# A change to a kernel

A Trainium2 kernel in raw Bass. Each change is traced through the code before it is run; then its result is given, and at the end why.

## The inputs

From the reference program:

~~~python
kernel_name = 'mk_conv_seq_d1_conv_nhwc512_r2_ec8667'
_drawn_inputs = setup_inputs
def setup_inputs(seed: int=0):
    np.random.seed(seed)
    _w = jnp.asarray
    def _rec_inputs():
        import jax
        import jax.numpy as jnp
        _gk = jax.random.key(seed)
        x = -0.000125 + 0.9999 * jax.random.normal(jax.random.fold_in(_gk, 1), (16, 32, 32, 256), jnp.float32)
        return x
    x = _rec_inputs()
    def _L0_conv_setup():
        import jax, jax.numpy as jnp
        import numpy as np
        C = 256
        def _maxpool2x2(x):
            B, H, W, Cc = x.shape
            return x.reshape(B, H // 2, 2, W // 2, 2, Cc).max(axis=(2, 4))
        key = jax.random.key(seed)
        ks = jax.random.split(key, 6)
        x = jax.random.normal(ks[0], (16, 32, 32, C), dtype=jnp.float32)
        s = lambda k, i, o: jax.random.normal(k, (i, o), dtype=jnp.float32) / np.sqrt(i)
        W_theta = s(ks[1], C, C // 8)
        W_phi = s(ks[2], C, C // 8)
        W_g = s(ks[3], C, C // 2)
        W_o = s(ks[4], C // 2, C)
        gamma = jnp.float32(0.7)
        return {'x': x, 'W_theta': W_theta, 'W_phi': W_phi, 'W_g': W_g, 'W_o': W_o, 'gamma': gamma}
    _L0_conv_all = _L0_conv_setup()
    _L0_conv_in = {k: v for k, v in _L0_conv_all.items() if k in ('W_theta', 'W_phi', 'W_g', 'W_o', 'gamma')}
    del _L0_conv_all
    return {'x': x, 'L0_conv_W_theta': _L0_conv_in['W_theta'], 'L0_conv_W_phi': _L0_conv_in['W_phi'], 'L0_conv_W_g': _L0_conv_in['W_g'], 'L0_conv_W_o': _L0_conv_in['W_o'], 'L0_conv_gamma': _L0_conv_in['gamma']}
def setup_inputs(seed=0):
    import zlib
    import numpy as np
    out = dict(_drawn_inputs(seed))
    spreads = {}
    factors = {}
    for name, (base, spread) in spreads.items():
        noise = np.random.default_rng([zlib.crc32(name.encode()), seed]).standard_normal(out[name].shape)
        drawn = base * np.exp(spread * noise) if base else spread * noise
        out[name] = jnp.asarray(drawn.astype(out[name].dtype))
    for name, factor in factors.items():
        out[name] = (out[name] * factor).astype(out[name].dtype)
    return out
~~~

## The kernel

This version passes the check below.

~~~python
import concourse.bass as bass
from concourse import mybir
from contextlib import ExitStack
B, H, W, C = 16, 32, 32, 256
P = 128
DK = C // 8
DV = C // 2
Q = H * W
NK = Q // 4
WIN = 4
TILES = Q // P
CC = C // P
KC = NK // P
HALF = Q // 2
HT = TILES // 2
THETA = 3 * DK
STACK = THETA + 2
GW = C + 2
PROJ = P + DV
WARM = 8
def nonlocal_block(nc, xt, xn, w_proj, w_out, out):
    f32, f32r = mybir.dt.float32, mybir.dt.float32r
    ALU = mybir.AluOpType
    ACT = mybir.ActivationFunctionType
    AX = mybir.AxisListType
    ctx = ExitStack()
    with ctx:
        def sb(name, shape, dt=f32):
            return ctx.enter_context(nc.sbuf_tensor(name, shape, dt))
        def bank(name):
            return ctx.enter_context(nc.psum_tensor(name, [P, HALF], f32))
        def sem(name):
            return ctx.enter_context(nc.semaphore(name))
        ident = sb("ident", [P, P])
        w_sb = sb("w_sb", [P, CC, PROJ])
        w_hi, w_lo = sb("w_hi", [P, CC, PROJ], f32r), sb("w_lo", [P, CC, PROJ], f32r)
        wo_sb, w_og = sb("wo_sb", [P, C + 1]), sb("w_og", [P, C])
        wo_hi, wo_lo = sb("wo_hi", [P, C], f32r), sb("wo_lo", [P, C], f32r)
        x_t = sb("x_t", [P, 2, 2, CC, HALF])
        x_hi, x_lo = sb("x_hi", [P, 2, 2, CC, HALF], f32r), sb("x_lo", [P, 2, 2, CC, HALF], f32r)
        x_n = sb("x_n", [P, 2, 2, HT, C])
        y_sb = sb("y_sb", [P, 2, HT, C])
        theta = sb("theta", [P, 3, Q], f32r)
        phi = sb("phi", [P, 3, NK], f32r)
        g_max = sb("g_max", [P, NK])
        g_hi, g_lo = sb("g_hi", [P, NK], f32r), sb("g_lo", [P, NK], f32r)
        G_hi, G_lo = sb("G_hi", [P, 3, KC, GW], f32r), sb("G_lo", [P, 3, KC, GW], f32r)
        neg_parts = sb("neg_parts", [P, P])
        neg_hi, neg_lo = sb("neg_hi", [TILES, P], f32r), sb("neg_lo", [TILES, P], f32r)
        e_sb = sb("e_sb", [P, 4, HALF])
        e_hi, e_lo = sb("e_hi", [P, 2, 4, HALF], f32r), sb("e_lo", [P, 2, 4, HALF], f32r)
        r_sum = sb("r_sum", [P, TILES])
        proj = [bank("proj0"), bank("proj1")]
        score = [bank("score0"), bank("score1")]
        shift = [bank("shift0"), bank("shift1")]
        outb = [bank("out0"), bank("out1")]
        neg_bank = score[1]
        phi_max = outb[1][THETA:P, 0:NK]
        LAST = B - 1
        def value_bank(i, h):
            return shift[h] if i < 2 else proj[h]
        def mix_bank(i):
            return outb[0] if i < 2 else proj[0] if i == LAST else score[0]
        def out_bank(i, t):
            if i >= LAST - 1:
                return (outb[0], outb[1], shift[0], shift[1])[t % 4]
            if i == LAST - 2:
                return (outb[0], outb[1], proj[0])[t % 3]
            return shift[t - 2] if t in (2, 3) else outb[t % 2]
        def shift_bank(i, n):
            if i == LAST:
                return (score[0], score[1], proj[1], score[0])[n]
            return shift[n % 2]
        w_in, wo_in, warm_ready = sem("w_in"), sem("wo_in"), sem("warm_ready")
        x0_in = sem("x0_in")
        xt_in = [[sem(f"xt_in{s}{h}") for h in range(2)] for s in range(2)]
        xn_in = [[sem(f"xn_in{s}{h}") for h in range(2)] for s in range(2)]
        neg_in = [sem(f"neg_in{s}") for s in range(3)]
        y_out = [sem(f"y_out{h}") for h in range(2)]
        fixed_ready, ident_zero, ident_ready = sem("fixed_ready"), sem("ident_zero"), sem("ident_ready")
        w_hi_ready, w_lo_ready = sem("w_hi_ready"), sem("w_lo_ready")
        wog_ready, wo_hi_ready, wo_lo_ready = sem("wog_ready"), sem("wo_hi_ready"), sem("wo_lo_ready")
        x0_hi_ready = [sem(f"x0_hi_ready{c}") for c in range(CC)]
        x0_lo_ready = sem("x0_lo_ready")
        x_hi_ready, x_lo_ready = sem("x_hi_ready"), sem("x_lo_ready")
        tp_ready, g_ready = sem("tp_ready"), sem("g_ready")
        theta_hi_ready, theta_lo_ready = sem("theta_hi_ready"), sem("theta_lo_ready")
        phi_pooled, phi_hi_ready, phi_lo_ready = sem("phi_pooled"), sem("phi_hi_ready"), sem("phi_lo_ready")
        g_pooled, g_hi_ready, g_lo_ready = sem("g_pooled"), sem("g_hi_ready"), sem("g_lo_ready")
        G_ready, G_hi_ready, G_lo_ready = sem("G_ready"), sem("G_hi_ready"), sem("G_lo_ready")
        score_ready, max_ready = sem("score_ready"), sem("max_ready")
        neg_hi_ready, neg_lo_ready = sem("neg_hi_ready"), sem("neg_lo_ready")
        neg_turned = sem("neg_turned")
        shifted_ready, e_ready, e_lo_ready = sem("shifted_ready"), sem("e_ready"), sem("e_lo_ready")
        out_ready, r_ready, y_ready = sem("out_ready"), sem("r_ready"), sem("y_ready")
        block = ctx.enter_context(nc.Block())
        def loads(i):
            return 16 * (i // 2 + 1)
        def loads_t(i, h):
            return loads(i) - 16 if i % 2 == 0 and h == 0 else loads(i)
        def neg_loads(i):
            return 32 * (i // 3 + 1)
        def max_row(i, r):
            return theta[THETA + r:THETA + r + 1, i % 3, :].bitcast(f32).rearrange("r (t n) -> r t n", t=TILES)
        def real(i):
            return 0 <= i < B
        @block.sync
        def _(sp):
            def load_t(i, h):
                if i >= 2:
                    sp.wait_ge(x_lo_ready, 2 * (i - 2) + h + 1)
                sp.dma_start(x_t[:, i % 2, h], xt[i, h]).then_inc(xt_in[i % 2][h], 16)
            def load_n(i, h):
                if i >= 2:
                    sp.wait_ge(y_ready, TILES * (i - 2) + HT * h + HT)
                sp.dma_start(x_n[:, i % 2, h], xn[i, h]).then_inc(xn_in[i % 2][h], 16)
            def max_into_stack(i):
                sp.wait_ge(neg_lo_ready, i + 1)
                sp.dma_start(max_row(i, 1), neg_lo[:, :].bitcast(f32)).then_inc(neg_in[i % 3], 16)
            def store(i, h):
                sp.wait_ge(y_ready, TILES * i + HT * h + HT)
                sp.dma_start(out[i, h], y_sb[:, h]).then_inc(y_out[h], 16)
            sp.dma_start(w_sb[:, :, :], w_proj).then_inc(w_in, 16)
            sp.dma_start(x_t[:, 0, 0], xt[0, 0]).then_inc(x0_in, 16)
            load_t(0, 1)
            sp.dma_start(wo_sb[:, :], w_out).then_inc(wo_in, 16)
            for i in (1, 2):
                for h in range(2):
                    load_t(i, h)
            for h in range(2):
                load_n(0, h)
            for h in range(2):
                load_t(3, h)
            max_into_stack(0)
            for s in range(2, LAST):
                a, b, d = s, s - 1, s - 2
                max_into_stack(b)
                for h in range(2):
                    if a + 2 < B:
                        load_t(a + 2, h)
                store(d, 0)
                for h in range(2):
                    load_n(b, h)
                store(d, 1)
            max_into_stack(LAST - 1)
            for h in range(2):
                load_n(LAST - 1, h)
            store(LAST - 2, 0)
            load_n(LAST, 0)
            max_into_stack(LAST)
            store(LAST - 2, 1)
            load_n(LAST, 1)
            store(LAST - 1, 0)
            store(LAST - 1, 1)
            store(LAST, 0)
            sp.wait_ge(y_ready, TILES * LAST + 6)
            sp.dma_start(out[LAST, 1, :, 0:2, :], y_sb[:, 1, 0:2, :]).then_inc(y_out[1], 16)
            sp.wait_ge(y_ready, TILES * LAST + 8)
            sp.dma_start(out[LAST, 1, :, 3:4, :], y_sb[:, 1, 3:4, :]).then_inc(y_out[1], 16)
            sp.wait_ge(y_out[0], 16 * B)
            sp.wait_ge(y_out[1], 16 * (B + 2))
        @block.tensor
        def _(pe):
            def first_project():
                for n, c in ((0, 0), (1, 0), (0, 1), (1, 1), (2, 1), (2, 0)):
                    if n == 0:
                        pe.wait_ge(x0_hi_ready[c], 1)
                        pe.wait_ge(w_hi_ready, 1)
                    elif n == 1:
                        pe.wait_ge(w_lo_ready, 1)
                    else:
                        pe.wait_ge(x0_lo_ready, 2 - c)
                    w, x = ((w_hi, x_hi), (w_lo, x_hi), (w_hi, x_lo))[n]
                    last = nc.tensor.matmul(proj[0][:, :], w[:, c, 0:P], x[:, 0, 0, c, :],
                                            start=(n == 0 and c == 0), stop=(n == 2 and c == 0))
                last.then_inc(tp_ready, 1)
            def project(i, h, cols, bank_, done):
                for c in range(CC):
                    for n, (w, x) in enumerate(((w_hi, x_hi), (w_lo, x_hi), (w_hi, x_lo))):
                        last = nc.tensor.matmul(bank_[:, :], w[:, c, cols:cols + P], x[:, i % 2, h, c, :],
                                                start=(c == 0 and n == 0), stop=(c == CC - 1 and n == 2))
                last.then_inc(done, 1)
            def theta_phi(i, h):
                if i in (1, 2):
                    pe.wait_ge(theta_lo_ready, 2 * (i - 1) + h + 1)
                    pe.wait_ge(phi_pooled, 2 * (i - 1) + h + 1)
                elif i > 2:
                    pe.wait_ge(g_pooled, 2 * (i - 1) + h + 1)
                if i == 0:
                    pe.wait_ge(x0_lo_ready, CC + 1)
                else:
                    pe.wait_ge(x_lo_ready, 2 * i + h + 1)
                project(i, h, 0, proj[h], tp_ready)
            def values(i, h):
                if i == 1:
                    pe.wait_ge(g_pooled, h + 1)
                elif i > 1:
                    pe.wait_ge(theta_lo_ready, 2 * i + h + 1)
                    pe.wait_ge(phi_pooled, 2 * i + h + 1)
                project(i, h, P, value_bank(i, h), g_ready)
            def scores(i, n):
                if n == 0:
                    pe.wait_ge(theta_lo_ready, 2 * i + 2)
                    pe.wait_ge(phi_lo_ready, i + 1)
                    if i == 1 or i == LAST:
                        pe.wait_ge(max_ready, 4 * (i - 1) + 3)
                    elif i > 1:
                        pe.wait_ge(G_lo_ready, i + 1)
                elif n == 1:
                    if i > 0:
                        pe.wait_ge(neg_lo_ready, i)
                else:
                    pe.wait_ge(max_ready, 4 * i + n - 1)
                for k in range(2):
                    t = 2 * n + k
                    last = nc.tensor.matmul(score[n % 2][:, NK * k:NK * (k + 1)],
                                            theta[0:THETA, i % 3, P * t:P * (t + 1)], phi[0:THETA, i % 3, :],
                                            start=(k == 0), stop=True, skip_group_check=True)
                last.then_inc(score_ready, 1)
            def turn_max(i):
                if i == 0:
                    pe.wait_ge(ident_ready, 1)
                    pe.wait_ge(fixed_ready, 4)
                pe.wait_ge(max_ready, 4 * i + 4)
                nc.tensor.transpose(neg_bank[:, 0:P], neg_parts[:, :], ident[:, :]).then_inc(neg_turned, 1)
            def mix(i):
                if i == 0:
                    pe.wait_ge(wo_lo_ready, 1)
                elif i == 1:
                    pe.wait_ge(G_lo_ready, 1)
                elif i == LAST:
                    pe.wait_ge(y_ready, TILES * (i - 2) + 6)
                else:
                    pe.wait_ge(max_ready, 4 * (i - 1) + 3)
                pe.wait_ge(g_hi_ready, i + 1)
                pe.wait_ge(g_lo_ready, i + 1)
                n = 0
                for k in range(KC):
                    cells = slice(P * k, P * (k + 1))
                    for g, w in ((g_hi, wo_hi), (g_hi, wo_lo), (g_lo, wo_hi)):
                        last = nc.tensor.matmul(mix_bank(i)[:, C * k:C * (k + 1)], g[:, cells], w[:, :],
                                                start=(n == 0), stop=(n % 3 == 2), skip_group_check=True)
                        n += 1
                last.then_inc(G_ready, 1)
            def shifted(i, n):
                h, k = divmod(n, KC)
                if n == 0:
                    pe.wait_ge(neg_in[i % 3], neg_loads(i))
                if i == LAST:
                    if n == 0:
                        pe.wait_ge(max_ready, 4 * i + 3)
                    elif n == 1:
                        pe.wait_ge(neg_lo_ready, i + 1)
                    elif n == 2:
                        pe.wait_ge(g_pooled, 2 * i + 2)
                    else:
                        pe.wait_ge(e_ready, 4 * i + 1)
                elif n >= 2:
                    pe.wait_ge(e_ready, 4 * i + n - 1)
                elif i == LAST - 1:
                    pe.wait_ge(e_ready, 4 * (i - 1) + n + 3)
                elif i > 0:
                    pe.wait_ge(y_ready, TILES * (i - 1) + 2 + n + 1)
                else:
                    pe.wait_ge(g_pooled, 2 + n + 1)
                nc.tensor.matmul(shift_bank(i, n)[:, :], phi[0:STACK, i % 3, P * k:P * (k + 1)],
                                 theta[0:STACK, i % 3, HALF * h:HALF * (h + 1)],
                                 start=True, stop=True).then_inc(shifted_ready, 1)
            def output(i, t):
                h, w = divmod(t, HT)
                if t == 0:
                    pe.wait_ge(G_lo_ready, max(i + 1, 2))
                if t == 1 and real(i + 2):
                    pe.wait_ge(phi_lo_ready, i + 3)
                if i == LAST:
                    pe.wait_ge(y_ready, TILES * i + t - 4 + 1)
                elif t < 2:
                    if i > 0:
                        pe.wait_ge(y_ready, TILES * (i - 1) + 6 + t + 1)
                elif i == LAST - 2 and t == 2:
                    pe.wait_ge(g_pooled, 2 * LAST + 1)
                elif i == LAST - 2:
                    pe.wait_ge(y_ready, TILES * i + t - 3 + 1)
                elif t < 4:
                    pe.wait_ge(e_ready, 4 * i + t + 1)
                elif i == LAST - 1:
                    pe.wait_ge(y_ready, TILES * i + t - 4 + 1)
                else:
                    pe.wait_ge(y_ready, TILES * i + (t - 4 if t < 6 else t - 2) + 1)
                cells = slice(P * w, P * (w + 1))
                n = 0
                for k in range(KC):
                    if w == 0:
                        pe.wait_ge(e_ready, 4 * i + KC * h + k + 1)
                    for e, G in ((e_hi, G_hi), (e_hi, G_lo), (e_lo, G_hi)):
                        if w == 0 and e is e_lo:
                            pe.wait_ge(e_lo_ready, 4 * i + KC * h + k + 1)
                        last = nc.tensor.matmul(out_bank(i, t)[:, 0:GW], e[:, i % 2, KC * h + k, cells], G[:, i % 3, k, :],
                                                start=(n == 0), stop=(n == 3 * KC - 1))
                        n += 1
                last.then_inc(out_ready, 1)
            def outputs(i, ts):
                for t in ts:
                    output(i, t)
            pe.wait_ge(warm_ready, 1)
            for n in range(WARM):
                nc.tensor.matmul(score[0][:, :], e_lo[:, 1, 3, 0:P], e_lo[:, 1, 3, :], start=True, stop=True)
            first_project()
            values(0, 0)
            theta_phi(0, 1)
            values(0, 1)
            theta_phi(1, 0)
            scores(0, 0)
            scores(0, 1)
            values(1, 0)
            scores(0, 2)
            scores(0, 3)
            theta_phi(1, 1)
            turn_max(0)
            values(1, 1)
            mix(0)
            theta_phi(2, 0)
            shifted(0, 0)
            scores(1, 0)
            shifted(0, 1)
            theta_phi(2, 1)
            mix(1)
            scores(1, 1)
            shifted(0, 2)
            values(2, 0)
            scores(1, 2)
            shifted(0, 3)
            values(2, 1)
            scores(1, 3)
            for s in range(2, B):
                a, b, d = s, s - 1, s - 2
                if s > 2:
                    for h in range(2):
                        theta_phi(a, h)
                        scores(b, h)
                        shifted(d, 2 + h)
                    for h in range(2):
                        values(a, h)
                        scores(b, 2 + h)
                if a < LAST:
                    outputs(d, (0, 1, 2))
                    turn_max(b)
                    outputs(d, (3, 4))
                    mix(a)
                    output(d, 5)
                    shifted(b, 0)
                    shifted(b, 1)
                    outputs(d, (6, 7))
            outputs(LAST - 2, (0, 1))
            turn_max(LAST - 1)
            scores(LAST, 0)
            outputs(LAST - 2, (2, 3))
            scores(LAST, 1)
            output(LAST - 2, 4)
            shifted(LAST - 1, 0)
            shifted(LAST - 1, 1)
            output(LAST - 2, 5)
            scores(LAST, 2)
            shifted(LAST - 1, 2)
            scores(LAST, 3)
            outputs(LAST - 2, (6, 7))
            shifted(LAST - 1, 3)
            turn_max(LAST)
            outputs(LAST - 1, (0, 1, 2, 3))
            shifted(LAST, 0)
            shifted(LAST, 1)
            shifted(LAST, 2)
            mix(LAST)
            output(LAST - 1, 4)
            shifted(LAST, 3)
            outputs(LAST - 1, (5, 6, 7))
            outputs(LAST, range(TILES))
        @block.scalar
        def _(act):
            def x_high(i, h):
                act.wait_ge(xt_in[i % 2][h], loads_t(i, h))
                if i >= 2:
                    act.wait_ge(g_ready, 2 * (i - 2) + h + 1)
                nc.scalar.copy(x_hi[:, i % 2, h], x_t[:, i % 2, h]).then_inc(x_hi_ready, 1)
            def first_x_high(c):
                act.wait_ge(x0_in, 16)
                nc.scalar.copy(x_hi[:, 0, 0, c, :], x_t[:, 0, 0, c, :]).then_inc(x0_hi_ready[c], 1)
            def theta_high(i, h):
                act.wait_ge(tp_ready, 2 * i + h + 1)
                nc.scalar.copy(theta[0:THETA, i % 3, HALF * h:HALF * (h + 1)],
                               proj[h][0:THETA, :]).then_inc(theta_hi_ready, 1)
            def phi_high(i):
                act.wait_ge(phi_pooled, 2 * i + 2)
                nc.scalar.copy(phi[0:DK, i % 3, :], phi_max)
                nc.scalar.copy(phi[DK:2 * DK, i % 3, :], phi_max).then_inc(phi_hi_ready, 1)
            def g_high(i):
                act.wait_ge(g_pooled, 2 * i + 2)
                if i > 0:
                    act.wait_ge(G_ready, i)
                nc.scalar.copy(g_hi[:, :], g_max[:, :]).then_inc(g_hi_ready, 1)
            def neg_high(i):
                act.wait_ge(neg_turned, i + 1)
                if i > 0:
                    act.wait_ge(neg_in[(i - 1) % 3], neg_loads(i - 1))
                nc.scalar.copy(neg_hi[:, :], neg_bank[0:TILES, 0:P]).then_inc(neg_hi_ready, 1)
                act.wait_ge(neg_hi_ready, i + 1)
                act.dma_start(max_row(i, 0), neg_hi[:, :].bitcast(f32)).then_inc(neg_in[i % 3], 16)
            def G_high(i):
                act.wait_ge(G_ready, i + 1)
                nc.scalar.copy(G_hi[:, i % 3, :, 0:C],
                               mix_bank(i)[:, :].rearrange("p (k c) -> p k c", k=KC)).then_inc(G_hi_ready, 1)
            def exps(i, n):
                h = n // KC
                act.wait_ge(shifted_ready, 4 * i + n + 1)
                if i >= 2:
                    act.wait_ge(out_ready, TILES * (i - 2) + HT * h + HT)
                nc.scalar.activation(e_hi[:, i % 2, n, :], shift_bank(i, n)[:, :], ACT.Exp)
                if i > 0:
                    act.wait_ge(e_lo_ready, 4 * (i - 1) + n + 1)
                nc.scalar.activation(e_sb[:, n, :], shift_bank(i, n)[:, :], ACT.Exp).then_inc(e_ready, 1)
            first_x_high(0)
            x_high(0, 1)
            theta_high(0, 0)
            x_high(1, 0)
            act.wait_ge(wog_ready, 1)
            nc.scalar.copy(wo_hi[:, :], w_og[:, :]).then_inc(wo_hi_ready, 1)
            x_high(1, 1)
            theta_high(0, 1)
            phi_high(0)
            x_high(2, 0)
            theta_high(1, 0)
            g_high(0)
            x_high(2, 1)
            theta_high(1, 1)
            neg_high(0)
            phi_high(1)
            G_high(0)
            g_high(1)
            theta_high(2, 0)
            exps(0, 0)
            exps(0, 1)
            theta_high(2, 1)
            G_high(1)
            phi_high(2)
            exps(0, 2)
            exps(0, 3)
            for s in range(2, B):
                a, b, d = s, s - 1, s - 2
                if s > 2:
                    for h in range(2):
                        theta_high(a, h)
                        exps(d, 2 + h)
                    phi_high(a)
                if a < LAST:
                    x_high(a + 1, 0)
                    x_high(a + 1, 1)
                if a < LAST:
                    g_high(a)
                neg_high(b)
                if a < LAST:
                    G_high(a)
                exps(b, 0)
                exps(b, 1)
            exps(LAST - 1, 2)
            neg_high(LAST)
            exps(LAST - 1, 3)
            g_high(LAST)
            exps(LAST, 0)
            exps(LAST, 1)
            G_high(LAST)
            exps(LAST, 2)
            exps(LAST, 3)
            act.wait_ge(y_ready, TILES * LAST + 7)
            act.dma_start(out[LAST, 1, :, 2:3, :], y_sb[:, 1, 2:3, :]).then_inc(y_out[1], 16)
        @block.gpsimd
        def _(pool):
            nc.gpsimd.memset(e_lo[:, 1, 3, :].bitcast(f32), 0.0).then_inc(warm_ready, 1)
            nc.gpsimd.memset(ident[:, :], 0.0).then_inc(ident_zero, 1)
            pool.wait_ge(ident_zero, 1)
            nc.gpsimd.affine_select(out=ident[:, :], in_=ident[:, :], compare_op=ALU.not_equal, fill=1.0,
                                    base=0, pattern=[[-1, P]], channel_multiplier=1).then_inc(ident_ready, 1)
            def x_low(i, h):
                pool.wait_ge(x_hi_ready, 2 * i + h)
                nc.gpsimd.tensor_tensor(x_lo[:, i % 2, h], x_t[:, i % 2, h], x_hi[:, i % 2, h].bitcast(f32),
                                        ALU.subtract).then_inc(x_lo_ready, 1)
            def e_low(i, n):
                pool.wait_ge(e_ready, 4 * i + n + 1)
                nc.gpsimd.tensor_tensor(e_lo[:, i % 2, n, :], e_sb[:, n, :], e_hi[:, i % 2, n, :].bitcast(f32),
                                        ALU.subtract).then_inc(e_lo_ready, 1)
            def g_low(i):
                pool.wait_ge(g_hi_ready, i + 1)
                nc.gpsimd.tensor_tensor(g_lo[:, :], g_max[:, :], g_hi[:, :].bitcast(f32),
                                        ALU.subtract).then_inc(g_lo_ready, 1)
            pool.wait_ge(wo_in, 16)
            nc.gpsimd.tensor_scalar(w_og[:, :], wo_sb[:, 0:C], wo_sb[:, C:C + 1], None, ALU.mult).then_inc(wog_ready, 1)
            pool.wait_ge(x0_lo_ready, CC + 1)
            nc.gpsimd.sem_inc(x_lo_ready, 2)
            x_low(1, 0)
            x_low(1, 1)
            pool.wait_ge(wo_hi_ready, 1)
            nc.gpsimd.tensor_tensor(wo_lo[:, :], w_og[:, :], wo_hi[:, :].bitcast(f32),
                                    ALU.subtract).then_inc(wo_lo_ready, 1)
            x_low(2, 0)
            g_low(0)
            x_low(2, 1)
            g_low(1)
            e_low(0, 0)
            e_low(0, 1)
            for s in range(2, B):
                a, b, d = s, s - 1, s - 2
                e_low(d, 2)
                e_low(d, 3)
                if a < LAST:
                    x_low(a + 1, 0)
                    g_low(a)
                    x_low(a + 1, 1)
                e_low(b, 0)
                e_low(b, 1)
            e_low(LAST - 1, 2)
            e_low(LAST - 1, 3)
            g_low(LAST)
            for n in range(4):
                e_low(LAST, n)
        @block.vector
        def _(dve):
            v = nc.vector
            def phi_pool(i, h):
                dve.wait_ge(tp_ready, 2 * i + h + 1)
                if h == 0 and i >= 3:
                    dve.wait_ge(y_ready, TILES * (i - 3) + TILES)
                elif h == 0 and i > 0:
                    dve.wait_ge(phi_lo_ready, i)
                v.tensor_reduce(phi_max[:, P * h:P * (h + 1)], proj[h][THETA:P, :].rearrange("p (w n) -> p n w", w=WIN),
                                AX.X, ALU.max).then_inc(phi_pooled, 1)
            def theta_low(i, h):
                rows, pixels = slice(DK, 2 * DK), slice(HALF * h, HALF * (h + 1))
                dve.wait_ge(theta_hi_ready, 2 * i + h + 1)
                v.tensor_tensor(theta[rows, i % 3, pixels], proj[h][rows, :], theta[rows, i % 3, pixels].bitcast(f32),
                                ALU.subtract).then_inc(theta_lo_ready, 1)
            def phi_low(i):
                dve.wait_ge(phi_hi_ready, i + 1)
                v.tensor_tensor(phi[2 * DK:THETA, i % 3, :], phi_max, phi[0:DK, i % 3, :].bitcast(f32),
                                ALU.subtract).then_inc(phi_lo_ready, 1)
            def g_pool(i, h):
                dve.wait_ge(g_ready, 2 * i + h + 1)
                if i > 0:
                    dve.wait_ge(g_lo_ready, i)
                v.tensor_reduce(g_max[:, P * h:P * (h + 1)], value_bank(i, h)[:, :].rearrange("p (w n) -> p n w", w=WIN),
                                AX.X, ALU.max).then_inc(g_pooled, 1)
            def maxima(i, n):
                dve.wait_ge(score_ready, 4 * i + n + 1)
                if n == 0 and i > 0:
                    dve.wait_ge(neg_turned, i)
                v.tensor_reduce(neg_parts[:, 2 * n:2 * n + 2], score[n % 2][:, :].rearrange("p (t k) -> p t k", t=2),
                                AX.X, ALU.max, negate=True).then_inc(max_ready, 1)
            def neg_low(i):
                dve.wait_ge(neg_hi_ready, i + 1)
                if i > 0:
                    dve.wait_ge(neg_in[(i - 1) % 3], neg_loads(i - 1))
                v.tensor_tensor(neg_lo[:, :], neg_bank[0:TILES, 0:P], neg_hi[:, :].bitcast(f32),
                                ALU.subtract).then_inc(neg_lo_ready, 1)
            def G_low(i):
                dve.wait_ge(G_hi_ready, i + 1)
                v.tensor_tensor(G_lo[:, i % 3, :, 0:C], mix_bank(i)[:, :].rearrange("p (k c) -> p k c", k=KC),
                                G_hi[:, i % 3, :, 0:C].bitcast(f32), ALU.subtract).then_inc(G_lo_ready, 1)
            def reciprocal(i, t):
                dve.wait_ge(out_ready, TILES * i + t + 1)
                v.reciprocal(r_sum[:, t:t + 1], out_bank(i, t)[:, C:C + 1]).then_inc(r_ready, 1)
            def finish(i, t):
                h, w = divmod(t, HT)
                if w == 0:
                    dve.wait_ge(xn_in[i % 2][h], loads(i))
                    if i > 0:
                        dve.wait_ge(y_out[h], 16 * i)
                dve.wait_ge(r_ready, TILES * i + t + 1)
                v.scalar_tensor_tensor(y_sb[:, h, w, :], out_bank(i, t)[:, 0:C], r_sum[:, t:t + 1],
                                       x_n[:, i % 2, h, w, :], ALU.mult, ALU.add).then_inc(y_ready, 1)
            v.memset(neg_parts[:, :], 0.0).then_inc(fixed_ready, 1)
            v.memset(phi[THETA:STACK, :, :].bitcast(f32), 1.0).then_inc(fixed_ready, 1)
            v.memset(G_hi[:, :, :, C:GW].bitcast(f32), 1.0).then_inc(fixed_ready, 1)
            v.memset(G_lo[:, :, :, C:GW].bitcast(f32), 0.0).then_inc(fixed_ready, 1)
            dve.wait_ge(w_in, 16)
            v.tensor_copy(w_hi[:, :, :], w_sb[:, :, :]).then_inc(w_hi_ready, 1)
            dve.wait_ge(w_hi_ready, 1)
            v.tensor_tensor(w_lo[:, :, :], w_sb[:, :, :], w_hi[:, :, :].bitcast(f32),
                            ALU.subtract).then_inc(w_lo_ready, 1)
            dve.wait_ge(x0_in, 16)
            v.tensor_copy(x_hi[:, 0, 0, 1, :], x_t[:, 0, 0, 1, :]).then_inc(x0_hi_ready[1], 1)
            for c in (1, 0):
                dve.wait_ge(x0_hi_ready[c], 1)
                v.tensor_tensor(x_lo[:, 0, 0, c, :], x_t[:, 0, 0, c, :], x_hi[:, 0, 0, c, :].bitcast(f32),
                                ALU.subtract).then_inc(x0_lo_ready, 1)
            def finishes(i, ts):
                for t in ts:
                    reciprocal(i, t)
                    finish(i, t)
            dve.wait_ge(x_hi_ready, 1)
            v.tensor_tensor(x_lo[:, 0, 1], x_t[:, 0, 1], x_hi[:, 0, 1].bitcast(f32),
                            ALU.subtract).then_inc(x0_lo_ready, 1)
            phi_pool(0, 0)
            theta_low(0, 0)
            phi_pool(0, 1)
            g_pool(0, 0)
            theta_low(0, 1)
            phi_low(0)
            g_pool(0, 1)
            phi_pool(1, 0)
            maxima(0, 0)
            maxima(0, 1)
            maxima(0, 2)
            maxima(0, 3)
            theta_low(1, 0)
            phi_pool(1, 1)
            neg_low(0)
            theta_low(1, 1)
            g_pool(1, 0)
            phi_low(1)
            g_pool(1, 1)
            G_low(0)
            phi_pool(2, 0)
            theta_low(2, 0)
            maxima(1, 0)
            phi_pool(2, 1)
            theta_low(2, 1)
            G_low(1)
            phi_low(2)
            maxima(1, 1)
            g_pool(2, 0)
            maxima(1, 2)
            g_pool(2, 1)
            maxima(1, 3)
            for s in range(2, B):
                a, b, d = s, s - 1, s - 2
                if s > 2:
                    for h in range(2):
                        phi_pool(a, h)
                        theta_low(a, h)
                        maxima(b, h)
                    phi_low(a)
                    g_pool(a, 0)
                    maxima(b, 2)
                    if a < LAST:
                        g_pool(a, 1)
                    maxima(b, 3)
                if a < LAST:
                    finishes(d, (0,))
                    neg_low(b)
                    finishes(d, (1, 2, 3, 4, 5))
                    G_low(a)
                    finishes(d, (6, 7))
            finishes(LAST - 2, (0,))
            neg_low(LAST - 1)
            finishes(LAST - 2, (1,))
            maxima(LAST, 0)
            finishes(LAST - 2, (2,))
            maxima(LAST, 1)
            finishes(LAST - 2, (3, 4))
            maxima(LAST, 2)
            finishes(LAST - 2, (5,))
            maxima(LAST, 3)
            finishes(LAST - 2, (6,))
            neg_low(LAST)
            finishes(LAST - 2, (7,))
            g_pool(LAST, 1)
            finishes(LAST - 1, (0, 1, 2, 3, 4))
            G_low(LAST)
            finishes(LAST - 1, (5, 6, 7))
            finishes(LAST, range(TILES))
_INS = ["x", "L0_conv_W_theta", "L0_conv_W_phi", "L0_conv_W_g", "L0_conv_W_o", "L0_conv_gamma"]
def kernel(**inputs):
    import numpy as _np
    import concourse.bacc as _bacc
    from concourse import mybir as _mybir
    from concourse.bass_utils import run_bass_kernel_spmd as _run
    nc = _bacc.Bacc("TRN2", target_bir_lowering=False, num_devices=1)
    x, w_t, w_p, w_g, w_o, gamma = (_np.asarray(inputs[name]) for name in _INS)
    cells = x.reshape(B, 2, 8, 2, 16, 2, C)
    laid = {
        "in_xt": cells.transpose(0, 1, 6, 3, 5, 4, 2).reshape(B, 2, CC, P, HALF).transpose(0, 1, 3, 2, 4),
        "in_xn": cells.transpose(0, 1, 4, 2, 3, 5, 6).reshape(B, 2, P, HT, C),
        "in_w_proj": _np.concatenate([w_t, w_t, w_t, w_p, w_g], axis=1).reshape(CC, P, PROJ).transpose(1, 0, 2),
        "in_w_out": _np.concatenate([w_o, _np.broadcast_to(_np.reshape(gamma, (1, 1)), (P, 1))], axis=1),
    }
    arrays, args = {}, []
    for name, a in laid.items():
        arrays[name] = _np.ascontiguousarray(a)
        args.append(nc.dram_tensor(name, a.shape, _mybir.dt.from_np(a.dtype), kind="ExternalInput").ap())
    out = nc.dram_tensor("out", (B, 2, P, HT, C), _mybir.dt.float32, kind="ExternalOutput").ap()
    nonlocal_block(nc, *args, out)
    r = _run(nc, [arrays], core_ids=[0])
    y = r.results[0]["out"].reshape(B, 2, 16, 8, 2, 2, C).transpose(0, 1, 3, 4, 2, 5, 6)
    return y.reshape(B, H, W, C)
~~~

## The check

Each version is built for the chip and then run in the instruction-level simulator with its race detector on. The run must end, and the outputs must be finite and agree with the reference within bounds. A version can fail by a data race, a semaphore race, a deadlock, NaN or inf, wrong values, a read of memory that it has not written, or a refusal by the build. The simulator fills memory that was never written with NaN and refuses most reads of bytes that still belong to an earlier tile. The race detector takes semaphore waits and drains, with what follows from them, as order. Queue order serves between TensorE's matmuls and transposes, except in the row-tile case below; on another engine it does not order a compute instruction's write after an earlier compute instruction's read, whatever the distance. It also counts as data races, when nothing orders them, two engines on one PSUM bank and 32-partition quadrant, reads included; two matmuls from different row tiles of one tiling mode into one bank and quadrant; and two Pool instructions in which different Q7 cores both read or both write the same 16 partitions, the cores being counted from each operand's start partition. A wait on an engine's compute instruction covers its earlier compute instructions. Most reads of SBUF or PSUM bytes last written under another tensor's name are refused, padding included.

## Change 1, to the kernel above

~~~diff
--- before.py
+++ after.py
@@ -62,10 +62,10 @@
         def mix_bank(i):
             return outb[0] if i < 2 else proj[0] if i == LAST else score[0]
         def out_bank(i, t):
-            if i >= LAST - 1:
-                return (outb[0], outb[1], shift[0], shift[1])[t % 4]
             if i == LAST - 2:
                 return (outb[0], outb[1], proj[0])[t % 3]
+            if i >= LAST - 1:
+                return proj[0] if i < LAST and t == 0 else (shift[1], outb[0], outb[1], shift[0])[t % 4]
             return shift[t - 2] if t in (2, 3) else outb[t % 2]
         def shift_bank(i, n):
             if i == LAST:
@@ -176,9 +176,16 @@
                 last.then_inc(tp_ready, 1)
             def project(i, h, cols, bank_, done):
                 for c in range(CC):
-                    for n, (w, x) in enumerate(((w_hi, x_hi), (w_lo, x_hi), (w_hi, x_lo))):
-                        last = nc.tensor.matmul(bank_[:, :], w[:, c, cols:cols + P], x[:, i % 2, h, c, :],
-                                                start=(c == 0 and n == 0), stop=(c == CC - 1 and n == 2))
+                    for n, w in enumerate((w_hi, w_lo)):
+                        nc.tensor.matmul(bank_[:, :], w[:, c, cols:cols + P], x_hi[:, i % 2, h, c, :],
+                                         start=(c == 0 and n == 0), stop=False)
+                for c in range(CC):
+                    if i == 0 and h == 1 and cols == 0:
+                        pe.wait_ge(x0_lo_ready, CC + 1 + c)
+                    elif i > 0 and cols == 0:
+                        pe.wait_ge(x_lo_ready, 2 * i + h + 1)
+                    last = nc.tensor.matmul(bank_[:, :], w_hi[:, c, cols:cols + P], x_lo[:, i % 2, h, c, :],
+                                            start=False, stop=(c == CC - 1))
                 last.then_inc(done, 1)
             def theta_phi(i, h):
                 if i in (1, 2):
@@ -186,10 +193,7 @@
                     pe.wait_ge(phi_pooled, 2 * (i - 1) + h + 1)
                 elif i > 2:
                     pe.wait_ge(g_pooled, 2 * (i - 1) + h + 1)
-                if i == 0:
-                    pe.wait_ge(x0_lo_ready, CC + 1)
-                else:
-                    pe.wait_ge(x_lo_ready, 2 * i + h + 1)
+                pe.wait_ge(x_hi_ready, 2 * i + h)
                 project(i, h, 0, proj[h], tp_ready)
             def values(i, h):
                 if i == 1:
@@ -201,6 +205,7 @@
             def scores(i, n):
                 if n == 0:
                     pe.wait_ge(theta_lo_ready, 2 * i + 2)
+                    pe.wait_ge(phi_hi_ready, 2 * i + 2)
                     pe.wait_ge(phi_lo_ready, i + 1)
                     if i == 1 or i == LAST:
                         pe.wait_ge(max_ready, 4 * (i - 1) + 3)
@@ -229,7 +234,7 @@
                 elif i == 1:
                     pe.wait_ge(G_lo_ready, 1)
                 elif i == LAST:
-                    pe.wait_ge(y_ready, TILES * (i - 2) + 6)
+                    pe.wait_ge(y_ready, TILES * (i - 1) + 1)
                 else:
                     pe.wait_ge(max_ready, 4 * (i - 1) + 3)
                 pe.wait_ge(g_hi_ready, i + 1)
@@ -271,9 +276,14 @@
                 if t == 0:
                     pe.wait_ge(G_lo_ready, max(i + 1, 2))
                 if t == 1 and real(i + 2):
+                    pe.wait_ge(phi_hi_ready, 2 * (i + 2) + 2)
                     pe.wait_ge(phi_lo_ready, i + 3)
-                if i == LAST:
+                if i == LAST or (i == LAST - 1 and t > 4):
                     pe.wait_ge(y_ready, TILES * i + t - 4 + 1)
+                elif i == LAST - 1 and t < 3:
+                    pe.wait_ge(y_ready, TILES * (i - 1) + 5 + t + 1)
+                elif i == LAST - 1:
+                    pe.wait_ge(e_ready, 4 * i + t)
                 elif t < 2:
                     if i > 0:
                         pe.wait_ge(y_ready, TILES * (i - 1) + 6 + t + 1)
@@ -283,8 +293,6 @@
                     pe.wait_ge(y_ready, TILES * i + t - 3 + 1)
                 elif t < 4:
                     pe.wait_ge(e_ready, 4 * i + t + 1)
-                elif i == LAST - 1:
-                    pe.wait_ge(y_ready, TILES * i + t - 4 + 1)
                 else:
                     pe.wait_ge(y_ready, TILES * i + (t - 4 if t < 6 else t - 2) + 1)
                 cells = slice(P * w, P * (w + 1))
@@ -320,12 +328,12 @@
             values(1, 1)
             mix(0)
             theta_phi(2, 0)
+            scores(1, 0)
+            theta_phi(2, 1)
             shifted(0, 0)
-            scores(1, 0)
             shifted(0, 1)
-            theta_phi(2, 1)
+            scores(1, 1)
             mix(1)
-            scores(1, 1)
             shifted(0, 2)
             values(2, 0)
             scores(1, 2)
@@ -361,8 +369,8 @@
             shifted(LAST - 1, 1)
             output(LAST - 2, 5)
             scores(LAST, 2)
+            scores(LAST, 3)
             shifted(LAST - 1, 2)
-            scores(LAST, 3)
             outputs(LAST - 2, (6, 7))
             shifted(LAST - 1, 3)
             turn_max(LAST)
@@ -391,8 +399,9 @@
                                proj[h][0:THETA, :]).then_inc(theta_hi_ready, 1)
             def phi_high(i):
                 act.wait_ge(phi_pooled, 2 * i + 2)
-                nc.scalar.copy(phi[0:DK, i % 3, :], phi_max)
-                nc.scalar.copy(phi[DK:2 * DK, i % 3, :], phi_max).then_inc(phi_hi_ready, 1)
+                nc.scalar.copy(phi[0:DK, i % 3, :], phi_max).then_inc(phi_hi_ready, 1)
+                act.wait_ge(phi_hi_ready, 2 * i + 1)
+                nc.scalar.copy(phi[DK:2 * DK, i % 3, :], phi[0:DK, i % 3, :].bitcast(f32)).then_inc(phi_hi_ready, 1)
             def g_high(i):
                 act.wait_ge(g_pooled, 2 * i + 2)
                 if i > 0:
@@ -422,15 +431,15 @@
             x_high(0, 1)
             theta_high(0, 0)
             x_high(1, 0)
+            theta_high(0, 1)
+            x_high(1, 1)
+            phi_high(0)
+            theta_high(1, 0)
             act.wait_ge(wog_ready, 1)
             nc.scalar.copy(wo_hi[:, :], w_og[:, :]).then_inc(wo_hi_ready, 1)
-            x_high(1, 1)
-            theta_high(0, 1)
-            phi_high(0)
             x_high(2, 0)
-            theta_high(1, 0)
+            x_high(2, 1)
             g_high(0)
-            x_high(2, 1)
             theta_high(1, 1)
             neg_high(0)
             phi_high(1)
@@ -451,10 +460,13 @@
                         theta_high(a, h)
                         exps(d, 2 + h)
                     phi_high(a)
-                if a < LAST:
+                if a == 2:
+                    x_high(a + 1, 0)
+                    g_high(a)
+                    x_high(a + 1, 1)
+                elif a < LAST:
                     x_high(a + 1, 0)
                     x_high(a + 1, 1)
-                if a < LAST:
                     g_high(a)
                 neg_high(b)
                 if a < LAST:
@@ -493,15 +505,15 @@
                                         ALU.subtract).then_inc(g_lo_ready, 1)
             pool.wait_ge(wo_in, 16)
             nc.gpsimd.tensor_scalar(w_og[:, :], wo_sb[:, 0:C], wo_sb[:, C:C + 1], None, ALU.mult).then_inc(wog_ready, 1)
-            pool.wait_ge(x0_lo_ready, CC + 1)
+            pool.wait_ge(x0_lo_ready, 2 * CC)
             nc.gpsimd.sem_inc(x_lo_ready, 2)
             x_low(1, 0)
             x_low(1, 1)
             pool.wait_ge(wo_hi_ready, 1)
             nc.gpsimd.tensor_tensor(wo_lo[:, :], w_og[:, :], wo_hi[:, :].bitcast(f32),
                                     ALU.subtract).then_inc(wo_lo_ready, 1)
+            g_low(0)
             x_low(2, 0)
-            g_low(0)
             x_low(2, 1)
             g_low(1)
             e_low(0, 0)
@@ -510,7 +522,11 @@
                 a, b, d = s, s - 1, s - 2
                 e_low(d, 2)
                 e_low(d, 3)
-                if a < LAST:
+                if a == 2:
+                    g_low(a)
+                    x_low(a + 1, 0)
+                    x_low(a + 1, 1)
+                elif a < LAST:
                     x_low(a + 1, 0)
                     g_low(a)
                     x_low(a + 1, 1)
@@ -529,6 +545,7 @@
                 if h == 0 and i >= 3:
                     dve.wait_ge(y_ready, TILES * (i - 3) + TILES)
                 elif h == 0 and i > 0:
+                    dve.wait_ge(phi_hi_ready, 2 * i)
                     dve.wait_ge(phi_lo_ready, i)
                 v.tensor_reduce(phi_max[:, P * h:P * (h + 1)], proj[h][THETA:P, :].rearrange("p (w n) -> p n w", w=WIN),
                                 AX.X, ALU.max).then_inc(phi_pooled, 1)
@@ -538,7 +555,7 @@
                 v.tensor_tensor(theta[rows, i % 3, pixels], proj[h][rows, :], theta[rows, i % 3, pixels].bitcast(f32),
                                 ALU.subtract).then_inc(theta_lo_ready, 1)
             def phi_low(i):
-                dve.wait_ge(phi_hi_ready, i + 1)
+                dve.wait_ge(phi_hi_ready, 2 * i + 1)
                 v.tensor_tensor(phi[2 * DK:THETA, i % 3, :], phi_max, phi[0:DK, i % 3, :].bitcast(f32),
                                 ALU.subtract).then_inc(phi_lo_ready, 1)
             def g_pool(i, h):
@@ -595,26 +612,27 @@
                     reciprocal(i, t)
                     finish(i, t)
             dve.wait_ge(x_hi_ready, 1)
-            v.tensor_tensor(x_lo[:, 0, 1], x_t[:, 0, 1], x_hi[:, 0, 1].bitcast(f32),
-                            ALU.subtract).then_inc(x0_lo_ready, 1)
+            for c in range(CC):
+                v.tensor_tensor(x_lo[:, 0, 1, c, :], x_t[:, 0, 1, c, :], x_hi[:, 0, 1, c, :].bitcast(f32),
+                                ALU.subtract).then_inc(x0_lo_ready, 1)
             phi_pool(0, 0)
             theta_low(0, 0)
             phi_pool(0, 1)
-            g_pool(0, 0)
             theta_low(0, 1)
             phi_low(0)
-            g_pool(0, 1)
-            phi_pool(1, 0)
+            g_pool(0, 0)
             maxima(0, 0)
             maxima(0, 1)
+            g_pool(0, 1)
             maxima(0, 2)
             maxima(0, 3)
+            phi_pool(1, 0)
             theta_low(1, 0)
+            neg_low(0)
             phi_pool(1, 1)
-            neg_low(0)
             theta_low(1, 1)
+            phi_low(1)
             g_pool(1, 0)
-            phi_low(1)
             g_pool(1, 1)
             G_low(0)
             phi_pool(2, 0)
@@ -622,9 +640,9 @@
             maxima(1, 0)
             phi_pool(2, 1)
             theta_low(2, 1)
+            maxima(1, 1)
             G_low(1)
             phi_low(2)
-            maxima(1, 1)
             g_pool(2, 0)
             maxima(1, 2)
             g_pool(2, 1)
@@ -656,11 +674,9 @@
             maxima(LAST, 1)
             finishes(LAST - 2, (3, 4))
             maxima(LAST, 2)
-            finishes(LAST - 2, (5,))
             maxima(LAST, 3)
-            finishes(LAST - 2, (6,))
+            finishes(LAST - 2, (5, 6, 7))
             neg_low(LAST)
-            finishes(LAST - 2, (7,))
             g_pool(LAST, 1)
             finishes(LAST - 1, (0, 1, 2, 3, 4))
             G_low(LAST)
~~~

### Trace

1. Hunks in order.
- `out_bank`: image 13 keeps (outb0, outb1, proj0)[t%3]. Image 14 has t0 in proj0. Otherwise images 14 and 15 use (shift1, outb0, outb1, shift0)[t%4].
- `project`: four x_hi matmuls first, then the two x_lo matmuls behind `x0_lo_ready` or `x_lo_ready`.
- `theta_phi`: waits `x_hi_ready >= 2i+h`.
- `scores`: adds `phi_hi_ready >= 2i+2`.
- `mix(LAST)`: `y_ready` 113, bank proj0.
- `output`: adds a `phi_hi_ready` wait and new waits for image 14.
- PE prologue and tail reordered.
- `phi_high`: two increments; the second copy reads `phi[0:DK]`.
- ACT prologue and a == 2 reordered.
- Pool: `x0_lo_ready >= 4`; `g_low` moved.
- DVE: `phi_pool` and `phi_low` counts; x_lo(0,1) split by c; prologue and tail reordered.

2. Semaphore counts. `x_hi_ready`: (0,1) gives 1, (1,0) gives 2, so (i,h) gives 2i+h, which matches. `x0_lo_ready`: 1 and 2 for half 0, then 3 for c=0 and 4 for c=1; `CC + 1 + c` matches, and so does Pool's 4. `x_lo_ready`: the `sem_inc` gives 2, x_low(1,0) gives 3 = 2i+h+1. `values` reads x_lo behind those same PE waits. `phi_hi_ready` reaches 2i+1 after the first copy and 2i+2 after the second. All edited waits match. Each semaphore keeps a single incrementing engine.

3. `phi_high` and bank outb1, quadrant 3. ACT's PSUM read is now the first copy only, and `phi_low` waits 2i+1 before reading `phi_max`. The second copy is SBUF to SBUF, from partitions 0-31 to 32-63. It waits 2i+1 for its input, written under the name `phi`. DVE reads the same rows at the same time; two SBUF reads do not conflict. `scores` waits 2i+2 for rows 32-63. Closed.

4. Can the prologue finish? PE positions: theta_phi(1,0), scores(0,0), scores(0,1), values(1,0), scores(0,2), scores(0,3), theta_phi(1,1), turn_max(0), values(1,1), mix(0).
- values(1,0) needs `g_pooled` 1, from g_pool(0,0), which follows only image-0 steps on DVE.
- theta_phi(1,0) needs x_high(1,0), theta_low(0,0) and x_low(1,0), all reachable.
- ACT: phi_high(0) precedes theta_high(1,0). x_high(2,h) needs `g_ready` 1 and 2 and loads gated on `x_lo_ready` 1 and 2. g_high(0) needs g_pool(0,1), which follows maxima(0,1); scores(0,1) needs nothing from later on ACT.
- Pool: g_low(0), then x_low(2,0) for theta_phi(2,0).
- DVE: neg_low(0) needs neg_high(0), behind theta_high(1,1), which needs theta_phi(1,1): `theta_lo_ready` 2, `phi_pooled` 2. Reachable.
- mix(0) needs wo_lo, g_hi 1, g_lo 1.
- theta_phi(2,0) needs theta_low(1,0). scores(1,0) needs phi_low(1) and phi_high(1), after phi_pool(1,1). theta_phi(2,1) needs `theta_lo_ready` 4.
- shifted(0,0) needs `g_pooled` 3: g_pool(1,0) needs g_low(0), done. scores(1,1) needs neg_low(0).
- ACT: exps(0,0), exps(0,1), theta_high(2,1), G_high(1). DVE: theta_low(2,1), maxima(1,1), G_low(1), phi_low(2). mix(1) needs G_low(0) and g_low(1), which sits behind x_low(2,1). No cycle.

5. Prologue overwrites.
- g_pool(0,1) writes other columns of `g_max`; g_high waits 2.
- values(1,0) into shift0 waits g_pool(0,0); values(1,1) waits 2.
- proj0: theta_high(1,0) and phi_pool(1,0) are both gated only by `tp_ready` 3. Do ACT and DVE meet in one quadrant? ACT reads rows 0-95, `phi_pool` rows 96-127. `theta_low` waits `theta_hi_ready`. No.
- phi_pool(1,0) writes `phi_max` after `phi_hi_ready` 2 and `phi_lo_ready` 1.
- score1: scores(0,3) waits `max_ready` 2; the transpose waits 4. scores(1,1) waits `neg_lo_ready` 1, which follows neg_high(0).
- values(2,0) writes proj0 after `theta_lo_ready` 5 and `phi_pooled` 5. mix(1) into outb0 waits G_low(0).

6. The a == 2 reorder. x_high(3,h) needs load_t(3,h), gated on `x_lo_ready` 3 and 4. g_high(2) needs `g_pooled` 6 and `G_ready` 2; g_pool(2,0) needs g_low(1). Pool's g_low(2) follows e_low(0,3), whose exp precedes x_high(3,0) on ACT. mix(2) needs g_low(2). `g_lo` is rewritten after `g_hi_ready` 3, which follows `G_ready` 2. SP issues load_t(4,0) after `x_lo_ready` 5; x_t slot 0 was read by x_high(2,0) before x_low(2,0). Closed.

7. Tail banks. Image 13, t0-7: outb0, outb1, proj0, outb0, outb1, proj0, outb0, outb1; finish(13,t) gives `y_ready` 105+t.
- (14,0) proj0: last reader (13,5) = 110; the wait is 104+5+0+1 = 110.
- (14,1) outb0: reader (13,6) = 111; wait 111.
- (14,2) outb1: reader (13,7) = 112; wait 112.
- (14,3) shift0: reader exps(14,2) gives `e_ready` 59; wait 56+3 = 59.
- (14,4) shift1: reader exps(14,3) gives 60; wait 60.
- (14,5..7) outb0, outb1, shift0: readers (14,1..3) = 114..116; waits 112+t-3 = 114..116.
- mix(15) proj0: reader finish(14,0) = 113; wait 113.
- (15,0) shift1: reader (14,4) = 117; wait 120-3 = 117. (15,1..3): readers (14,5..7) = 118..120; waits match. t >= 4 waits t-4 of the same image.
- `finish` follows its `reciprocal` through `r_ready`, so both reads are covered. Each `output` starts its group with `start=True`.

8. Tail score banks. scores(15,2) into score0 waits 61 (maxima(15,0)); scores(15,3) waits 62. shifted(14,2) into shift0 waits `e_ready` 57; shifted(14,3) waits 58. shifted(15,0) into score0 waits `max_ready` 63; shifted(15,1) waits `neg_lo_ready` 16; shifted(15,2) into proj1 waits `g_pooled` 32. All present.

9. Can the tail finish? DVE: finishes(13,3-4), maxima(15,2), maxima(15,3), finishes(13,5-7), neg_low(15), g_pool(15,1), finishes(14,0-4), G_low(15).
- PE output(13,5) waits 107; output(13,6) waits 108; output(13,7) waits 109. All precede maxima(15,2).
- scores(15,2) and (15,3) need maxima(15,0) and (15,1), earlier on DVE.
- turn_max(15) needs `max_ready` 64 and follows outputs(13,6-7).
- ACT: exps(14,2), neg_high(15), exps(14,3), g_high(15). output(14,0) needs 110 and `e_ready` 57, 58; (14,2) needs 112, given before neg_low(15); (14,3) needs 59.
- shifted(15,0) needs `neg_in`: SP's max_into_stack(15) follows load_n(15,0), waiting 104+4 = 108, and store(13,0) at 108. finish(13,4) needs `y_out[1]` 208, from store(12,1), issued earlier.
- finish(14,0) needs xn(14,0) and store(13,0), both issued. finish(14,4) needs store(13,1), behind max_into_stack(15), which needs neg_low(15), earlier on DVE.
- mix(15) needs 113 and g_low(15): Pool passes e_low(14,3), then g_high(15) needs `g_pooled` 32. output(14,4) follows mix(15) and needs `e_lo_ready` 59, 60. finish(14,4) then precedes G_low(15), which output(15,0) needs. No cycle.

10. neg_high(15) on ACT reads score1 after `neg_turned` 16; neg_low(15) follows `neg_hi_ready` 16. output(13,1) waits `phi_hi_ready` 32 and `phi_lo_ready` 16, both given in loop trip s = 15. The reordered `project` adds the same six products in one group opened by the first matmul.

11. No fault was found. The riskiest accesses are output(14,0) and mix(15) into proj0, closed by `y_ready` 110 and 113, and the second `phi_high` copy, closed by `act.wait_ge(phi_hi_ready, 2 * i + 1)`. The forecast is a pass.

Verdict before the run: it passes the check (chance of passing: 85 in 100).

### Result

The version passed the check. It also gave the right result on a Trainium2 chip.

## Why change 1 passed

A near version failed with a data race:

~~~text
PsumBankConflict: PSUM bank conflict (core 0): DVE READ(out1) and the earlier Activation READ(out1) both use PSUM bank 7, partitions 96-127, and nothing orders them: the earlier instruction is Activation instruction #8 and engine DVE is only synchronized with Activation instructions through #7.
Prior Instruction I-2504 : ACT TensorCopy out=[dt.float32r@phi_set+24576:[[768, 32], [1, 256]]] in=[dt.float32@out1_set+49152:[[512, 32], [1, 256]]]  update:S[phi_hi_ready]++1
[cut]
~~~

From that version to this one:

~~~diff
--- before.py
+++ after.py
@@ -401,5 +401,6 @@
                 act.wait_ge(phi_pooled, 2 * i + 2)
                 nc.scalar.copy(phi[0:DK, i % 3, :], phi_max).then_inc(phi_hi_ready, 1)
-                nc.scalar.copy(phi[DK:2 * DK, i % 3, :], phi_max).then_inc(phi_hi_ready, 1)
+                act.wait_ge(phi_hi_ready, 2 * i + 1)
+                nc.scalar.copy(phi[DK:2 * DK, i % 3, :], phi[0:DK, i % 3, :].bitcast(f32)).then_inc(phi_hi_ready, 1)
             def g_high(i):
                 act.wait_ge(g_pooled, 2 * i + 2)
~~~

The tightest place is `phi_high`. The change gives it two increments and lets `phi_low` start at `dve.wait_ge(phi_hi_ready, 2 * i + 1)`, after the first copy only. `phi_low` reads `phi_max`, which is `outb[1][THETA:P, 0:NK]`, partitions 96-127.

The deciding rule is in the Trainium skill, "PSUM — Partial Sum Buffer": two engines on one bank and quadrant at once collide, read against read included. The message agrees.

In the near version the second copy still read `phi_max`. I-2504 is that copy: it writes `phi_set+24576` (32 × 768, row 32) and reads `out1_set+49152` (96 × 512, row 96). It is Activation #8, the second copy of `phi_high(0)`, and DVE had waited only through #7, the first copy. The DVE read is likely `phi_low(0)`. The kernel before the change had the same two PSUM reads, but its single increment sat on the second copy, so `phi_low` waited for both.

This version takes the second copy from SBUF, `phi[0:DK, i % 3, :].bitcast(f32)`, so ScalarE is finished with `out1` at count 2i+1. `act.wait_ge(phi_hi_ready, 2 * i + 1)` orders that read after the first copy's write; a version without it was not run. Readers of rows 32-63 wait for 2i+2 in `scores`.

The trace in hindsight. Step 3 decided it: it found that ScalarE's only read of `phi_max` is now the first copy; the near version's message turns on the second copy's read, which is gone here. The tail waits of steps 7 to 9 recount correctly.

Two statements are false, and neither affects the verdict.
- Step 2, "Each semaphore keeps a single incrementing engine": `neg_in` and `y_out[1]` are raised by DMAs issued from both SP and ACT.
- Step 5, "both gated only by `tp_ready` 3": `phi_pool(1,0)` also waits `phi_hi_ready` 2 and `phi_lo_ready` 1.

The pass settles that the reordered prologue and tail finish and that the new `proj[0]` hand-overs are ordered.

To carry over. When a semaphore increment is split so that a consumer on another engine starts after the first of several instructions, check whether the remaining instructions still touch the PSUM bank and quadrant the consumer uses, reads included. If one now reads the engine's own earlier output from SBUF, check that it waits for that write.
